# A change to a kernel

A Trainium2 kernel in raw Bass for eight cores. Each change is traced through the code before it is run; then its result is given, and at the end why.

## The inputs

From the reference program:

~~~python
kernel_name = 'mk_prb_d1_jaxref_r4_9d6eb3'
_drawn_inputs = setup_inputs
def setup_inputs(seed: int=0):
    np.random.seed(seed)
    _w = jnp.asarray
    def _L0_attn_setup():
        import jax, jax.numpy as jnp
        import numpy as np
        N_HEAD = 16
        MA_K = 0.02
        LEAKY_SLOPE = 0.02
        NEG_INF = -1000000000.0
        def _heads(t, H):
            B, T, C = t.shape
            return t.reshape(B, T, H, C // H).transpose(0, 2, 1, 3)
        key = jax.random.key(seed)
        k1, k2, k3, k4 = jax.random.split(key, 4)
        B, T, C = (2, 512, 256)
        x = jax.random.normal(k1, (B, T, C), dtype=jnp.float32)
        s = 1.0 / np.sqrt(C)
        W_attn = jax.random.normal(k2, (C, 2 * C), dtype=jnp.float32) * s
        W_k2 = jax.random.normal(k3, (C, C), dtype=jnp.float32) * s
        W_proj = jax.random.normal(k4, (C, C), dtype=jnp.float32) * s
        return {'x': x, 'W_attn': W_attn, 'W_k2': W_k2, 'W_proj': W_proj}
    _L0_attn_in = _L0_attn_setup()
    def _L0_ffn_setup():
        import jax, jax.numpy as jnp
        import numpy as np
        DIM = 256
        def _reference_tuple_inner(x, W_r, W_k, W_v, mu_r, mu_k):
            B, T, C = x.shape
            x_prev = jnp.concatenate([jnp.zeros((B, 1, C), x.dtype), x[:, :-1, :]], axis=1)
            xr = mu_r * x + (1.0 - mu_r) * x_prev
            xk = mu_k * x + (1.0 - mu_k) * x_prev
            r = jax.nn.sigmoid(jnp.einsum('btc,dc->btd', xr, W_r))
            k = jnp.einsum('btc,dc->btd', xk, W_k)
            k_act = jnp.square(jax.nn.relu(k))
            out = r * jnp.einsum('btc,dc->btd', k_act, W_v)
            new_state = x[:, -1, :]
            return (out, new_state)
        key = jax.random.key(seed)
        ks = jax.random.split(key, 6)
        B, T, C = (8, 512, DIM)
        x = jax.random.normal(ks[0], (B, T, C), dtype=jnp.float32)
        s = 1.0 / np.sqrt(C)
        W_r = jax.random.uniform(ks[1], (C, C), jnp.float32, -s, s)
        W_k = jax.random.uniform(ks[2], (C, C), jnp.float32, -s, s)
        W_v = jax.random.uniform(ks[3], (C, C), jnp.float32, -s, s)
        mu_r = jax.random.uniform(ks[4], (C,), jnp.float32)
        mu_k = jax.random.uniform(ks[5], (C,), jnp.float32)
        return {'x': x, 'W_r': W_r, 'W_k': W_k, 'W_v': W_v, 'mu_r': mu_r, 'mu_k': mu_k}
    _L0_ffn_in = _L0_ffn_setup()
    _d = {'L0_attn_x': _L0_attn_in['x'], 'L0_attn_W_attn': _L0_attn_in['W_attn'], 'L0_attn_W_k2': _L0_attn_in['W_k2'], 'L0_attn_W_proj': _L0_attn_in['W_proj'], 'L0_ffn_W_r': _L0_ffn_in['W_r'], 'L0_ffn_W_k': _L0_ffn_in['W_k'], 'L0_ffn_W_v': _L0_ffn_in['W_v'], 'L0_ffn_mu_r': _L0_ffn_in['mu_r'], 'L0_ffn_mu_k': _L0_ffn_in['mu_k']}
    _x0 = _d['L0_attn_x']
    _d['L0_attn_x'] = jax.random.normal(jax.random.fold_in(jax.random.key(seed), 1), (4, 2048, 256), dtype=_x0.dtype)
    del _x0
    return _d
def setup_inputs(seed=0):
    import zlib
    import numpy as np
    out = dict(_drawn_inputs(seed))
    spreads = {}
    factors = {'L0_attn_W_k2': 64.0,
     'L0_ffn_W_r': 8.0,
     'L0_ffn_W_k': 8.0,
     'L0_ffn_W_v': 8.0,
     'L0_ffn_mu_r': 8.0,
     'L0_ffn_mu_k': 8.0,
     'L0_attn_W_attn': 8.0,
     'L0_attn_W_proj': 6.532}
    for name, (base, spread) in spreads.items():
        noise = np.random.default_rng([zlib.crc32(name.encode()), seed]).standard_normal(out[name].shape)
        drawn = base * np.exp(spread * noise) if base else spread * noise
        out[name] = jnp.asarray(drawn.astype(out[name].dtype))
    for name, factor in factors.items():
        out[name] = (out[name] * factor).astype(out[name].dtype)
    return out
~~~

## The kernel

This version passes the check below. Parts that the changes do not touch are left out, as marked.

~~~python
import concourse.bass as bass
from concourse import mybir
from contextlib import ExitStack
FP32 = mybir.dt.float32
BF16 = mybir.dt.bfloat16
FP16 = mybir.dt.float16
INT32 = mybir.dt.int32
ALU = mybir.AluOpType
ACT = mybir.ActivationFunctionType
AX = mybir.AxisListType
CORES = 8
BATCHES = 4
SHARERS = CORES // BATCHES
T, C = 2048, 256
H = 16
D = C // H
P = 128
CB = C // P
CH = 512
TPC = CH // P
CPB = T // CH
TPB = T // P
OWN = T // SHARERS
# ... lines 24 to 26 left out
QH = 4
NQ = H // QH
# ... lines 29 to 35 left out
HALVES = 2
# ... lines 37 to 41 left out
HIDE_ROW = SH + HALVES
# ... lines 43 to 45 left out
HALF_BOUND = 2.0 ** 10
# ... lines 47 to 49 left out
SLOTS = 3
START = 16
class Scratch:
    def __init__(self, nc):
        def dram(name, shape, dt):
            return nc.dram_tensor(name, shape, dt, kind="Internal").ap()
        self.xn = dram("xn_scratch", [T + 1, C], FP32)
        self.q = dram("q_scratch", [HALVES, C, T], FP16)
        self.k = dram("k_scratch", [HALVES, C, T], FP16)
# ... lines 59 to 61 left out
class OwnInputs:
    def __init__(self, nc, ctx):
        def sb(name, shape):
            return ctx.enter_context(nc.sbuf_tensor(name, shape, FP32))
# ... lines 66 to 70 left out
        self.parity = sb("parity", [P, 2])
        self.parity_made = ctx.enter_context(nc.semaphore("parity_made"))
        self.vnext_loaded = ctx.enter_context(nc.semaphore("vnext_loaded"))
# ... lines 74 to 80 stand in the diff
        def sb(name, shape, dt=FP32):
            return ctx.enter_context(nc.sbuf_tensor(name, shape, dt))
        def sem(name):
            return ctx.enter_context(nc.semaphore(name))
        self.q = sb("qst0", [P, HP, CH], FP16)
        self.k = sb("kst0", [P, HP, CH], FP16)
        self.halfscale = sb("halfscale", [P, 2])
        self.expscale = sb("expscale", [P, 1])
        self.ident = sb("a_ident", [P, P], FP16)
        self.pick = [sb(f"pick{i}", [P, P], FP16) for i in range(2)]
        self.pick_lower = sb("pick_lower", [P, P], FP16)
        self.mask_kq = sb("mask_kq", [P, HROWS], FP16)
        self.mask_upper = sb("mask_upper", [P, HROWS], FP16)
# ... lines 94 to 96 left out
        self.hide = sb("hide", [P, 1])
        self.fill_pair = [sb("fill_before_pair", [P, 2], FP16), sb("fill_own_pair", [P, 2], FP16)]
        self.hide_pair = sb("hide_pair", [P, 2], FP16)
        self.fill_upper = sb("fill_upper", [P, 1])
        self.pmax = [sb(f"pmax{i}", [P, QH * TPC, CPB]) for i in range(2)]
        self.nmax = sb("nmax", [P, QH * TPC])
        self.npart = sb("npart", [P, HALVES, QH * TPC], FP16)
        self.mrow = [sb(f"mrow{i}", [QH * TPC, HALVES, P], FP16) for i in range(2)]
        self.sums = [sb(f"sums{i}", [P, CH], BF16) for i in range(SLOTS)]
        self.q_loaded, self.k_loaded = sem("q_loaded0"), sem("k_loaded0")
        self.steps = {name: sem(name) for name in self.STEPS}
        self.hidden_loaded = sem("hidden_loaded")
        self.scaled = sem("scaled")
        self.consts = sem("a_consts")
        self.filled = sem("filled")
        self.k_cleared, self.q_cleared = sem("k_cleared0"), sem("q_cleared0")
# ... lines 113 to 120 left out
def load_halves(sp, dst, halves, src, c, loaded):
    for e in range(SHARE):
        for i, part in enumerate(halves):
            row = HROWS * e + D * i
            rows = src[part, :, CH * c:CH * (c + 1)].rearrange("(a e d) t -> e d a t", e=SHARE, d=D)
            sp.dma_start(dst[row:row + D, :, :], rows[e]).then_inc(loaded, 16)
def project_stage(nc, ap, scr, val, first, mix, ctx_stores):
    with ExitStack() as ctx:
        def sb(name, shape, dt=FP32):
            return ctx.enter_context(nc.sbuf_tensor(name, shape, dt))
        def sem(name):
            return ctx.enter_context(nc.semaphore(name))
# ... lines 133 to 154 left out
        xn = [sb(f"xn{i}", [P, TPC, C]) for i in range(2)]
# ... lines 156 to 159 left out
        part = sb("part", [P, 4, HALVES, CH], FP16)
        ka = [sb(f"ka{i}", [P, TPC, C]) for i in range(OWN_CHUNK)]
        ka += [mix.ka[:, TPC * f:TPC * (f + 1), :] for f in range(OWN_CHUNKS)]
        rgate = sb("rgate", [P, TPC, C])
        kact = sb("kact", [P, CB, CH])
        res = sb("res", [P, TPC, C])
# ... lines 166 to 178 left out
        def step_sem(name):
            started.append(sem(name))
            return started[-1]
        def store_sem(name):
            started.append(ctx_stores.enter_context(nc.semaphore(name)))
# ... lines 184 to 230 left out
        with nc.Block() as block:
            @block.vector
            def _(dve):
# ... lines 234 to 241 left out
                def deviation(g):
# ... lines 243 to 248 left out
                    nc.vector.tensor_tensor(t1[:, some], inv[:, some], inv[:, some], ALU.mult).then_inc(chain, 1)
                    dve.wait_ge(chain, base + 3)
                    nc.vector.tensor_tensor(t2[:, some], t1[:, some], var[:, some], ALU.mult).then_inc(chain, 1)
                    dve.wait_ge(chain, base + 4)
                    nc.vector.tensor_scalar(t1[:, some], t2[:, some], -0.5, 1.5, ALU.mult, ALU.add).then_inc(chain, 1)
                    dve.wait_ge(chain, base + 5)
                    nc.vector.tensor_tensor(rstd[:, some], t1[:, some], inv[:, some], ALU.mult).then_inc(chain, 1)
                    nc.vector.tensor_copy(mean[:, some], mv[:, some, 0]).then_inc(chain, 1)
                    dve.wait_ge(chain, base + CHAIN)
                def normalise(c):
# ... lines 259 to 261 left out
                    for j in range(TPC):
                        i = TPC * c + j
                        nc.vector.tensor_scalar(xn[c % 2][:, j, :], x_all[:, i, :], mean[:, i:i + 1], rstd[:, i:i + 1],
                                                ALU.subtract, ALU.mult).then_inc(xn_done, 1)
                def half_scales():
# ... lines 267 to 297 left out
                    dve.sem_inc(first.scaled, 1)
                def shift(c):
# ... lines 300 to 305 left out
                    nc.vector.tensor_tensor(diff[:, :, :], cur[:, :, 1:CH + 1], cur[:, :, 0:CH],
                                            ALU.subtract).then_inc(diff_done, 1)
# ... lines 308 to 310 left out
                    for use, dst in ((1, xk), (0, diff)):
                        if use == 0:
                            dve.wait_ge(mixed, START + f * 4 + CB)
                        for k in range(CB):
                            nc.vector.scalar_tensor_tensor(
                                out=dst[:, k, :], in0=diff[:, k, :], scalar=mu[:, use, k:k + 1],
                                in1=cur[:, k, 0:CH], op0=ALU.mult, op1=ALU.add).then_inc(mixed, 1)
                def halves(c):
                    f = c - OWN_CHUNK
                    for m in range(4):
# ... lines 321 to 323 left out
                        nc.vector.scalar_tensor_tensor(out=part[:, m, 1, :], in0=bank[2 + m][:, :],
                                                       scalar=first.halfscale[:, m // CB:m // CB + 1],
                                                       in1=part[:, m, 0, :], op0=ALU.mult,
                                                       op1=ALU.subtract).then_inc(low_done, 1)
                        if f >= 0 and m < CB:
                            qan = mix.qa[:, m, CH * f:CH * (f + 1)]
                            nc.vector.scalar_tensor_tensor(out=qan, in0=bank[2 + m][:, :], scalar=-SCALE,
                                                           in1=qan, op0=ALU.mult, op1=ALU.max).then_inc(qan_done, 1)
                def odd_heads(f):
                    dve.wait_ge(mix.parity_made, mix.PARITY_STEPS)
                    for m in range(CB):
                        dve.wait_ge(katz_done[0], START + f * CB + m + 1)
                        nc.vector.tensor_scalar(mix.kat[1][:, m, CH * f:CH * (f + 1)], bank[6 + m][:, :],
                                                mix.parity[:, 1:2], None, ALU.mult).then_inc(katz_done[1], 1)
                def residual(c):
                    f = c - OWN_CHUNK
                    dve.wait_ge(res_stored, START + f * 16)
                    for u in range(2):
# ... lines 342 to 346 left out
                        nc.vector.tensor_tensor(out, bank[4 + u][:, :], gated, ALU.mult).then_inc(rv_done, 1)
# ... lines 348 to 372 left out
            def _(pe):
# ... lines 374 to 385 left out
                def turn_rows(c):
                    pe.wait_ge(xn_done, START + c * TPC + TPC)
# ... lines 388 to 472 left out
            def _(act):
                def copy_rows(c):
                    act.wait_ge(mixed, START + own_before(c - 1) * 4)
                    act.wait_ge(edge_done, START + own_before(c))
                    for k in range(CB):
                        act.wait_ge(xt_done, START + c * CB + k + 1)
                        nc.scalar.activation(xnt[c % 2][:, k, 1:CH + 1], bank[k][:, :],
                                             ACT.Copy).then_inc(xnt_copied, 1)
# ... lines 481 to 501 left out
                def copy_weights(i, src):
                    act.wait_ge(wt_done, i + 1)
                    nc.scalar.activation(w_ffn_t[i][:, :, :].rearrange("p k c -> p (k c)"), src[:, :],
                                         ACT.Copy).then_inc(wt_copied, 1)
# ... lines 506 to 559 left out
            def _(pool):
# ... lines 561 to 613 left out
                def make_fill():
# ... lines 615 to 634 left out
                    done(nc.gpsimd.tensor_tensor(rest[:, :], rest[:, :], first.hidden[:, :], ALU.mult))
                    done(nc.gpsimd.tensor_tensor(before[:, :], own[:, :], rest[:, :], ALU.add))
                    pairs = ((first.fill_pair[0], before), (first.fill_pair[1], own), (first.hide_pair, first.hide))
# ... lines 638 to 640 left out
                for c in range(CPB):
                    pool.wait_ge(consts, 4)
                    pool.wait_ge(xn_done, START + c * TPC + TPC)
                    pool.sem_inc(gate, 1)
                    tiles = slice(TPC * c, TPC * (c + 1))
# ... lines 646 to 648 left out
                    if c == 0:
# ... lines 650 to 652 left out
                        nc.gpsimd.memset(as_pairs(first.q[:, :, :]), 0.0).then_inc(first.q_cleared, 1)
            @block.sync
            def _(sp):
                def rows(dram, c):
                    return dram[CH * c:CH * (c + 1), :].rearrange("(j p) c -> p j c", p=P)
                for c in range(CPB):
                    tiles = slice(TPC * c, TPC * (c + 1))
# ... lines 660 to 668 left out
                for c in range(CPB):
# ... lines 670 to 672 left out
                    sp.wait_ge(xn_done, START + c * TPC + TPC)
# ... lines 674 to 677 left out
                    for m in range(4):
# ... lines 679 to 681 left out
                        sp.dma_start(dst[:, channels, ts].rearrange("s r t -> r s t"), part[:, m, :, :]
# ... lines 683 to 686 left out
                    if c == 1:
                        sp.wait_ge(part_stored, START + 64)
                        sp.wait_ge(first.k_cleared, 1)
                        sp.wait_ge(first.q_cleared, 1)
# ... lines 691 to 698 left out
class EarlierInputs:
    TILES = 2
    LOADED = 16 * 3
    def __init__(self, nc, ctx, scr, b):
        def sb(name, shape):
            return ctx.enter_context(nc.sbuf_tensor(f"{name}{b}", shape, FP32))
# ... lines 705 to 716 left out
class MixStart:
    def __init__(self, nc, ctx):
        def sb(name, shape):
            return ctx.enter_context(nc.sbuf_tensor(name, shape, FP32))
# ... lines 721 to 724 left out
        self.seen = sb("seen", [P, 1])
# ... lines 726 to 728 left out
        self.steps = {name: ctx.enter_context(nc.semaphore(name)) for name in self.STEPS}
# ... lines 730 to 734 left out
    def make(self, nc, pool, hidden):
# ... lines 736 to 739 left out
        nc.gpsimd.tensor_scalar(self.seen[:, :], hidden[:, :], -1.0, 1.0, ALU.mult, ALU.add).then_inc(self.consts, 1)
# ... lines 741 to 754 left out
        nc.gpsimd.tensor_tensor(self.own_before[:, :], own[:, :], self.seen[:, :].to_broadcast([P, H]), ALU.mult
                                ).then_inc(self.consts, 1)
        pool.wait_ge(self.consts, self.MADE)
def attention_stage(nc, ap, scr, val, first, start, mix, w_proj, w_loaded):
    BUFS = 2
    PROBS = 3
    LOADS = SHARE * len(Q_HALVES)
    PAIR = QH // SHARE
    LOWEST = -3.0e38
    cells = [(c, n) for c in range(CPB) for n in range(NQ)]
    NG = len(cells)
    blocks = [(g, j) for g, (c, _) in enumerate(cells) for j in range(TPC * (c + 1))]
# ... lines 767 to 773 stand in the diff
        c, _ = cells[g]
        def diagonal(i, h):
            if i == 1:
# ... lines 777 to 781 left out
        for i in range(TPC):
# ... lines 783 to 786 left out
        assert sum(len(unit) for unit in found) == TPC * QH * (c + 1)
        return [("unit", g, unit) for unit in found]
    BEFORE_TURN = 3
    peaks = []
    for g in range(NG):
        todo = units(g)
        if g:
            todo.insert(BEFORE_TURN, ("turn", g - 1))
        peaks += todo
    peaks.append(("turn", NG - 1))
# ... lines 797 to 802 stand in the diff
        return slice(HROWS * (h % SHARE), HROWS * (h % SHARE + 1))
    def width(g, i, seg):
        return P * (i + 1) if seg == cells[g][0] else CH
# ... lines 806 to 809 left out
    def work(c, j):
        return CH - cut(c, j) + (MASK_COLUMNS if j >= TPC * c else 0)
    def order():
        ready = [min(turn_of[g] + 1 + AFTER_TURN, len(peaks)) for g in range(NG)] + [len(peaks)]
        goal = list(ready)
        for g in range(1, NG - 1):
# ... lines 816 to 818 left out
        for b, (g, j) in enumerate(blocks):
            columns = [work(cells[g][0], i) for i in range(TPC * (cells[g][0] + 1))]
            whole = sum(columns[:len(columns) - EARLY]) if g == NG - 2 else sum(columns)
# ... lines 822 to 824 left out
            plan.append((b, range(w, upto), before))
            w = upto
        assert w == len(peaks)
# ... lines 828 to 831 left out
    steps = []
    for b, todo, before in order():
        g, j = blocks[b]
        steps += [("peak", w, 0) for w in todo[:before]]
        for x in range(3):
            if x < 2:
                steps.append(("scores", b, x))
            elif b:
                steps.append(("product", b - 1, 0))
            share = (len(todo) - before + 2 - x) // (3 - x)
            steps += [("peak", w, 0) for w in todo[before:before + share]]
            before += share
        tile = j - FIRST_EARLY
        if g == NG - 1 and 0 <= tile <= NE:
            if tile < NE:
                steps.append(("early_turn", tile, 0))
# ... lines 848 to 853 stand in the diff
            other_half = 1 - peaks[which][2][-1][1] % SHARE
        elif kind == "scores":
            first_half[which, half] = other_half
    with ExitStack() as ctx:
        def sb(name, shape, dt=FP32):
            return ctx.enter_context(nc.sbuf_tensor(name, shape, dt))
        def sem(name):
            return ctx.enter_context(nc.semaphore(name))
        qst = [first.q] + [sb(f"qst{i}", [P, HP, CH], FP16) for i in range(1, BUFS)]
        kst = [first.k] + [sb(f"kst{c}", [P, HP, CH], FP16) for c in range(1, CPB)]
        prob = [sb(f"prob{i}", [P, 2, CH]) for i in range(2 * PROBS)]
        earlier = [EarlierInputs(nc, ctx, scr, b) for b in range(EARLIER_BUFS)]
        early_den = [sb(f"early_den{i}", [P, H]) for i in range(2)]
# ... lines 867 to 872 stand in the diff
        acc = ctx.enter_context(nc.psum_tensor("acc", [P, CH], FP32))
        slot = [ctx.enter_context(nc.psum_tensor(f"slot{i}", [P, CH], FP32)) for i in range(SLOTS)]
        k_cleared = [first.k_cleared] + [sem(f"k_cleared{c}") for c in range(1, CPB)]
        q_cleared = [first.q_cleared] + [sem(f"q_cleared{c}") for c in range(1, CPB)]
        q_loaded = [first.q_loaded] + [sem(f"q_loaded{c}") for c in range(1, CPB)]
        k_loaded = [first.k_loaded] + [sem(f"k_loaded{c}") for c in range(1, CPB)]
        m_loaded = [sem(f"m_loaded{g}") for g in range(NG)]
        yt, y_stored = start.yt, start.y_stored
        steps_of = first.steps
# ... lines 882 to 887 stand in the diff
        acc_copied = steps_of["acc_copied"]
        early_turned = steps_of["early_turned"]
        early_den_done = steps_of["early_den_done"]
        early_y_done = steps_of["early_y_done"]
        early_e_done = steps_of["early_e_done"]
        early_added = steps_of["early_added"]
        early_kept = steps_of["early_kept"]
        early_summed = steps_of["early_summed"]
# ... lines 896 to 902 left out
        with nc.Block() as block:
            @block.sync
            def _(sp):
                def load(c):
                    sp.wait_ge(k_cleared[c], 1)
                    load_halves(sp, kst[c], K_HALVES, scr.k, c, k_loaded[c])
                    sp.wait_ge(q_cleared[c], 1 if c < BUFS else SHARE)
# ... lines 910 to 916 stand in the diff
                            sp.dma_start(qst[c % BUFS][row:row + 1, head:head + PAIR, :
                                                       ].rearrange("o a (i t) -> o (a i) t", t=P),
                                         mrow[g % 2][COLS // SHARE * e:COLS // SHARE * (e + 1), i, :]
                                         ).then_inc(m_loaded[g], 16)
# ... lines 921 to 937 left out
                for tile in range(EARLIER_BUFS * EarlierInputs.TILES, NE, EarlierInputs.TILES):
                    sp.wait_ge(early_added, START + tile - (EARLIER_BUFS - 1) * EarlierInputs.TILES)
# ... lines 940 to 952 stand in the diff
                                                qst[c % BUFS][rows_of(h), column(n, h), P * i:P * (i + 1)],
                                                kst[seg][rows_of(h), column(n, h), 0:wd], start=True, stop=True)
                    last.then_inc(peak_scored, 1)
# ... lines 956 to 963 stand in the diff
                    last.then_inc(peak_scored, 1)
                def scores(b, half):
# ... lines 966 to 969 left out
                    diag = j >= TPC * c
                    if j == 0 and half == 0:
                        pe.wait_ge(m_loaded[g], ROWS_STORED)
                    pe.wait_ge(exp_done, START + 2 * b + half - 1)
                    halves = (first_half[b, half], 1 - first_half[b, half])
                    for e in halves:
                        h = 2 * half + e
                        keys = kst[j // TPC][rows_of(h), column(n, h), P * (j % TPC):P * (j % TPC + 1)]
                        last = nc.tensor.matmul(score[half][:, e, 0:wd], keys,
                                                qst[c % BUFS][rows_of(h), column(n, h), t0:CH],
                                                start=True, stop=not diag)
                    if diag:
                        for part in range(2):
                            for e in halves:
                                rows, queries = rows_of(e), slice(HROWS * part, HROWS * (part + 1))
                                last = nc.tensor.matmul(score[half][:, e, queries], first.pick[part][rows, :],
                                                        first.mask_kq[rows, :], start=False, stop=(part == 1))
                    last.then_inc(scored, 1)
                def product(b):
# ... lines 989 to 991 left out
                    pe.wait_ge(exp_done, START + 2 * b + 2)
                    if b == 0:
                        pe.wait_ge(acc_cleared, 1)
                    if j == 0:
                        pe.wait_ge(acc_copied, START + g)
                    for h in range(QH):
                        p = prob[(2 * b + h // 2) % (2 * PROBS)]
                        last = nc.tensor.matmul(acc[PAD * h:PAD * h + VW, cut(c, j):CH],
                                                val[:, j, VW * (QH * n + h):VW * (QH * n + h + 1)],
                                                p[:, h % 2, 0:wd], start=(j == 0), stop=(j == TPC * (c + 1) - 1))
                    last.then_inc(pv_done, 1)
# ... lines 1003 to 1009 stand in the diff
                    for q in range(NQ):
                        last = nc.tensor.transpose(slot[j % 2][:, P * q:P * (q + 1)],
                                                   x.yraw[:, q, P * i:P * (i + 1)], start.ident[:, :])
                    last.then_inc(early_turned, 1)
                def early_add(j):
# ... lines 1015 to 1017 left out
                    for k in range(CB):
                        last = nc.tensor.matmul(slot[2][:, P * k:P * (k + 1)], x.ka[:, i, P * k:P * (k + 1)],
                                                early_e[j % 2][:, P * k:P * (k + 1)], start=True, stop=True)
                    last.then_inc(early_added, 1)
                for kind, which, half in steps:
                    if kind == "peak":
                        turn(which) if peaks[which][0] == "turn" else peak(which)
                    elif kind == "scores":
                        scores(which, half)
                    elif kind == "product":
                        product(which)
                    elif kind == "early_turn":
                        early_turn(which)
                    else:
                        early_add(which)
            @block.gpsimd
# ... lines 1034 to 1040 stand in the diff
                    if c:
# ... lines 1042 to 1051 stand in the diff
                    pool.wait_ge(early_y_done, START + j + 1)
# ... lines 1053 to 1070 stand in the diff
                    act.wait_ge(pv_done, START + first_block[g + 1])
                    c, n = cells[g]
                    if c < OWN_CHUNK:
                        act.wait_ge(y_stored[g % 2], g // 2 * 16)
                        dst = yt[g % 2][:, :]
# ... lines 1076 to 1081 stand in the diff
                act.wait_ge(first.scaled, 1)
                act.reg_load(by, first.expscale[0:1, 0:1].bitcast(INT32))
                for c in range(1, CPB):
# ... lines 1085 to 1090 stand in the diff
                    for half in range(2):
# ... lines 1092 to 1097 stand in the diff
            @block.vector
            def _(dve):
# ... lines 1100 to 1106 stand in the diff
                        column_of = TPC * (PAIR * (h % SHARE) + h // SHARE) + i
                        src, dst = slot[w % SLOTS][:, at:at + wd], pmax[g % 2][:, column_of, seg:seg + 1]
                        if seg == cells[g][0]:
                            dve.sem_inc(gate, 1)
                            last = nc.vector.tensor_tensor_reduce(out=sums[w % SLOTS][:, at:at + wd], in0=src,
                                                                  in1=mask_qk[:, CH - wd:CH],
                                                                  scale=1.0, scalar=LOWEST, op0=ALU.add, op1=ALU.max,
                                                                  accum_out=dst)
                        else:
# ... lines 1116 to 1141 stand in the diff
                    nc.vector.reciprocal(early_den[j % 2][:, :], sums_of[:, :, D]).then_inc(early_den_done, 1)
                    dve.wait_ge(early_den_done, START + j + 1)
                    dve.wait_ge(early_e_done, START + j - 1)
                    nc.vector.tensor_tensor(early_y[j % 2][:, :, :], sums_of[:, :, 0:D],
                                            early_den[j % 2][:, :].unsqueeze(2).to_broadcast([P, H, D]),
                                            ALU.mult).then_inc(early_y_done, 1)
                def early_keep(j):
# ... lines 1149 to 1152 left out
                    nc.vector.tensor_tensor(dst[:, :].rearrange("p (h d) -> p h d", d=D),
                                            slot[2][:, 0:C].rearrange("p (h d) -> p h d", d=D),
                                            start.own_before[:, :].unsqueeze(2).to_broadcast([P, H, D]),
                                            ALU.mult).then_inc(early_kept, 1)
                    if j:
                        dve.wait_ge(early_kept, START + j + 1)
                        dve.wait_ge(early_summed, START + j - 1)
                        nc.vector.tensor_tensor(start.state[:, :], start.state[:, :], added[j % 2][:, :],
# ... lines 1161 to 1169 stand in the diff
                for j in range(NE):
                    early_attention(j)
                    if j:
                        early_keep(j - 1)
                early_keep(NE - 1)
def mix_stage(nc, ap, scr, start, mix, w_proj, w_loaded):
# ... lines 1176 to 1182 left out
    with ExitStack() as ctx:
        def sb(name, shape, dt=FP32):
            return ctx.enter_context(nc.sbuf_tensor(name, shape, dt))
        def sem(name):
            return ctx.enter_context(nc.semaphore(name))
# ... lines 1188 to 1192 left out
        am = [sb(f"am{i}", [P, NQ, QH, P]) for i in range(2)]
# ... lines 1194 to 1196 left out
        abank = [ctx.enter_context(nc.psum_tensor(f"abank{i}", [P, QH, P], FP32)) for i in range(NQ)]
# ... lines 1198 to 1201 left out
        steps = start.steps
# ... lines 1203 to 1218 left out
        with nc.Block() as block:
            @block.sync
            def _(sp):
# ... lines 1222 to 1225 left out
            def _(pe):
                def span(k):
                    return slice(P * k, P * (k + 1))
                def turn(k):
# ... lines 1230 to 1234 left out
                def inner(k):
                    pe.wait_ge(am_done, START + k * NQ)
                    for h in sorted(range(H), key=lambda h: place(h)[::-1]):
# ... lines 1238 to 1241 left out
                        if i == QH - 1:
# ... lines 1243 to 1283 left out
                turn(0)
                inner(0)
                inner(1)
                for k in range(NT):
# ... lines 1288 to 1290 left out
                    if k + 1 < NT:
                        turn(k + 1)
# ... lines 1293 to 1297 left out
            def _(pool):
# ... lines 1299 to 1301 left out
                def error(k):
# ... lines 1303 to 1306 left out
                    nc.gpsimd.tensor_tensor(e[k % 2][:, :, :].rearrange("p a (b x) -> p (a b) x", x=EW)[:, :, 0:D],
                                            y[k % 2][:, :, :],
                                            mix.vnext[:, k, :].rearrange("p (h d) -> p h d", d=D),
                                            ALU.subtract).then_inc(e_done, 1)
# ... lines 1311 to 1320 left out
            def _(act):
# ... lines 1322 to 1336 left out
            def _(dve):
                def attention(k):
# ... lines 1339 to 1344 left out
                    nc.vector.tensor_tensor(y[k % 2][:, :, :], sums[:, :, 0:D],
                                            den[k % 2][:, :].unsqueeze(2).to_broadcast([P, H, D]),
                                            ALU.mult).then_inc(y_done, 1)
                def masks(k, some):
                    dve.wait_ge(o_done, START + k - 1)
                    for a in some:
                        dve.wait_ge(a_done, START + k * NQ + a + 1)
                        nc.vector.tensor_tensor(am[k % 2][:, a, :, :], abank[a][:, :, :],
                                                strict[:, :].unsqueeze(1).to_broadcast([P, QH, P]),
                                                ALU.mult).then_inc(am_done, 1)
                def own_blocks(k):
                    dve.wait_ge(s_done, START + k + 1)
                    dve.wait_ge(state_done, START + k - 1)
                    nc.vector.tensor_tensor(snew[k % 2][:, :].rearrange("p (h d) -> p h d", d=D),
                                            kbank[:, C:2 * C].rearrange("p (h d) -> p h d", d=D),
                                            own[:, :].unsqueeze(2).to_broadcast([P, H, D]),
                                            ALU.mult).then_inc(snew_done, 1)
# ... lines 1362 to 1395 left out
def kernel(L0_attn_x, L0_attn_W_attn, L0_attn_W_k2, L0_attn_W_proj, L0_ffn_W_r, L0_ffn_W_k, L0_ffn_W_v,
# ... lines 1397 to 1403 left out
    for core in range(CORES):
# ... lines 1405 to 1411 left out
    args = [nc.dram_tensor(name, a.shape, FP32, kind="ExternalInput").ap() for name, a in each[0].items()]
    args.append(nc.dram_tensor("out", (OWN, C), FP32, kind="ExternalOutput").ap())
# ... lines 1414 to 1417 left out
~~~

## The check

Each version is built for the chip and then run in the instruction-level simulator with its race detector on. The run must end, and the outputs must be finite and agree with the reference within bounds. A version can fail by a data race, a semaphore race, a deadlock, NaN or inf, wrong values, a read of memory that it has not written, or a refusal by the build. The simulator fills memory that was never written with NaN and refuses most reads of bytes that still belong to an earlier tile. The race detector takes semaphore waits and drains, with what follows from them, as order. Queue order serves between TensorE's matmuls and transposes, except in the row-tile case below; on another engine it does not order a compute instruction's write after an earlier compute instruction's read, whatever the distance. It also counts as data races, when nothing orders them, two engines on one PSUM bank and 32-partition quadrant, reads included; two matmuls from different row tiles of one tiling mode into one bank and quadrant; and two Pool instructions in which different Q7 cores both read or both write the same 16 partitions, the cores being counted from each operand's start partition. A wait on an engine's compute instruction covers its earlier compute instructions. Most reads of SBUF or PSUM bytes last written under another tensor's name are refused, padding included.

## Change 1, to the kernel above

~~~diff
--- before.py
+++ after.py
@@ -74,7 +74,7 @@
     PARITY_STEPS = 1 + MBLOCKS + 1
 class FirstChunk:
     STEPS = (
-        "peak_scored", "peak_read", "nmax_done", "scored", "exp_done", "pv_done", "acc_copied", "early_turned",
+        "peak_scored", "peak_read", "nmax_done", "npart_done", "rows_kept", "scored", "exp_done", "pv_done", "acc_copied", "early_turned",
         "early_den_done", "early_y_done", "early_e_done", "early_added", "early_kept", "early_summed")
     MASK_STEPS = 7 + 2 + 5 + 2 + 1 + 5 + 4
     def __init__(self, nc, ctx):
@@ -767,7 +767,7 @@
     first_block = [blocks.index((g, 0)) for g in range(NG)] + [len(blocks)]
     COLS = QH * TPC
     ROWS_STORED = 16 * HALVES * SHARE
-    NEGATE = 3
+    PARTS = 3
     def cut(c, j):
         return max(0, P * (j - TPC * c))
     def units(g):
@@ -797,6 +797,9 @@
     last_unit = {item[1]: w for w, item in enumerate(peaks) if item[0] == "unit"}
     first_unit = {item[1]: w for w, item in reversed(list(enumerate(peaks))) if item[0] == "unit"}
     turn_of = {item[1]: w for w, item in enumerate(peaks) if item[0] == "turn"}
+    units_to = []
+    for item in peaks:
+        units_to.append((units_to[-1] if units_to else 0) + (item[0] == "unit"))
     def column(n, h):
         return PAIR * n + h // SHARE
     def rows_of(h):
@@ -848,6 +851,12 @@
             if tile:
                 steps.append(("early_add", tile - 1, 0))
     steps.append(("product", len(blocks) - 1, 0))
+    turns_behind, part = {}, -1
+    for kind, which, _ in steps:
+        if kind == "scores":
+            part += 1
+        elif kind == "peak" and peaks[which][0] == "turn":
+            turns_behind.setdefault(part, []).append(which)
     other_half, first_half = 1, {}
     for kind, which, half in steps:
         if kind == "peak" and peaks[which][0] == "unit":
@@ -867,6 +876,7 @@
         early_y = [sb(f"early_y{i}", [P, H, D]) for i in range(2)]
         early_e = [sb(f"early_e{i}", [P, C]) for i in range(2)]
         added = [sb(f"added{i}", [P, C]) for i in range(2)]
+        scaled = sb("scaled", [P, QH * TPC])
         pmax, nmax, npart, mrow, sums = first.pmax, first.nmax, first.npart, first.mrow, first.sums
         ident, mask_qk = first.ident, first.mask_qk
         score = [ctx.enter_context(nc.psum_tensor(f"score{i}", [P, 2, CH], FP32)) for i in range(2)]
@@ -882,6 +892,8 @@
         peak_scored = steps_of["peak_scored"]
         peak_read = steps_of["peak_read"]
         nmax_done = steps_of["nmax_done"]
+        npart_done = steps_of["npart_done"]
+        rows_kept = steps_of["rows_kept"]
         scored = steps_of["scored"]
         exp_done = steps_of["exp_done"]
         pv_done = steps_of["pv_done"]
@@ -910,7 +922,7 @@
                     load_halves(sp, qst[c % BUFS], Q_HALVES, scr.q, c, q_loaded[c])
                 def rows(g):
                     c, n = cells[g]
-                    sp.wait_ge(peak_read, START + turn_of[g] + 1)
+                    sp.wait_ge(rows_kept, START + g + 1)
                     for e in range(SHARE):
                         for i in range(HALVES):
                             row, head = HROWS * e + SH + i, PAIR * n
@@ -940,13 +952,20 @@
                     earlier_of(tile)[0].load(sp, tile)
             @block.tensor
             def _(pe):
+                def wait_slot(w):
+                    if w < SLOTS:
+                        return
+                    if peaks[w - SLOTS][0] == "turn":
+                        pe.wait_ge(rows_kept, START + peaks[w - SLOTS][1] + 1)
+                    else:
+                        pe.wait_ge(peak_read, START + units_to[w - SLOTS])
                 def peak(w):
                     _, g, unit = peaks[w]
                     c, n = cells[g]
                     if w == first_unit[g] and n == 0:
                         pe.wait_ge(q_loaded[c], 16 * LOADS)
                         pe.wait_ge(k_loaded[c], 16 * LOADS)
-                    pe.wait_ge(peak_read, START + w - SLOTS + 1)
+                    wait_slot(w)
                     for i, h, seg, at in unit:
                         wd = width(g, i, seg)
                         last = nc.tensor.matmul(slot[w % SLOTS][:, at:at + wd],
@@ -956,8 +975,8 @@
                 def turn(w):
                     g = peaks[w][1]
                     dst = slot[w % SLOTS][:, :].bitcast(FP16)
-                    pe.wait_ge(peak_read, START + w - SLOTS + 1)
-                    pe.wait_ge(nmax_done, START + (g + 1) * NEGATE)
+                    wait_slot(w)
+                    pe.wait_ge(npart_done, START + (g + 1) * PARTS)
                     pe.sem_inc(gate, 1)
                     for i in range(HALVES):
                         last = nc.tensor.transpose(dst[0:COLS, P * i:P * (i + 1)], npart[:, i, :], ident[:, :])
@@ -1003,7 +1022,8 @@
                 def early_turn(j):
                     x, use, i = earlier_of(j)
                     if j == 0:
-                        pe.wait_ge(peak_read, START + len(peaks))
+                        pe.wait_ge(peak_read, START + units_to[-1])
+                        pe.wait_ge(rows_kept, START + NG)
                         pe.wait_ge(start.consts, MixStart.MADE)
                     pe.wait_ge(x.loaded, EarlierInputs.LOADED * (use + 1))
                     pe.wait_ge(early_y_done, START + j - 1)
@@ -1034,7 +1054,7 @@
             def _(pool):
                 first.wait_stores(pool)
                 nc.gpsimd.memset(as_pairs(qst[1][:, :, :]), 0.0).then_inc(q_cleared[1], 1)
-                def hide(c, e):
+                def hide(c, e, parts_before):
                     assert c + BUFS >= OWN_CHUNK
                     pool.wait_ge(pv_done, START + first_block[NQ * (c + 1)])
                     pool.wait_ge(q_cleared[1], 1)
@@ -1042,10 +1062,12 @@
                         pool.wait_ge(q_cleared[c + BUFS - 1], SHARE)
                     if e:
                         pool.wait_ge(q_cleared[c + BUFS], e)
+                    pool.wait_ge(npart_done, START + PARTS * parts_before)
                     rows = slice(HROWS * e + HIDE_FROM, HROWS * (e + 1))
                     nc.gpsimd.tensor_copy(as_pairs(qst[c % BUFS][rows, :, :]),
                                           first.hide_pair[rows, :].bitcast(FP32).to_broadcast(
                                               [HROWS // 2, HP * CH // 2])).then_inc(q_cleared[c + BUFS], 1)
+                    pool.wait_ge(q_cleared[c + BUFS], e + 1)
                 def early_error(j):
                     x, use, i = earlier_of(j)
                     pool.wait_ge(x.loaded, EarlierInputs.LOADED * (use + 1))
@@ -1053,18 +1075,35 @@
                     pool.wait_ge(early_added, START + j - 1)
                     nc.gpsimd.tensor_tensor(early_e[j % 2][:, :], early_y[j % 2][:, :, :].rearrange("p h d -> p (h d)"),
                                             x.vnext[:, i, :], ALU.subtract).then_inc(early_e_done, 1)
+                def parts_of(g):
+                    pool.wait_ge(nmax_done, START + g + 1)
+                    if g:
+                        pool.wait_ge(peak_scored, START + turn_of[g - 1] + 1)
+                    nc.gpsimd.tensor_scalar(npart[:, 0, :], nmax[:, :], 1.0 / HALF_BOUND, None, ALU.mult
+                                            ).then_inc(npart_done, 1)
+                    nc.gpsimd.tensor_scalar(scaled[:, :], nmax[:, :], 1.0 / HALF_BOUND, None, ALU.mult
+                                            ).then_inc(npart_done, 1)
+                    pool.wait_ge(npart_done, START + g * PARTS + 2)
+                    nc.gpsimd.tensor_tensor(npart[:, 1, :], scaled[:, :], npart[:, 0, :], ALU.subtract
+                                            ).then_inc(npart_done, 1)
                 start.make(nc, pool, first.hidden)
+                pool.wait_ge(q_cleared[1], 1)
+                parts_of(0)
+                parts_of(1)
                 for g, (c, n) in enumerate(cells):
+                    if g + 2 < NG:
+                        parts_of(g + 2)
                     if g == NG - 1:
+                        pool.wait_ge(npart_done, START + PARTS * NG)
                         for j in range(NE):
                             early_error(j)
                     if c < OWN_CHUNK:
                         pool.wait_ge(acc_copied, START + g + 1)
                         pool.dma_start(scr.y[n, :, CH * c:CH * (c + 1)], yt[g % 2][:, :]).then_inc(y_stored[g % 2], 16)
                     if n == NQ - 1 and c + BUFS < CPB:
-                        hide(c, 0)
+                        hide(c, 0, min(g + 3, NG))
                     if n == 0 and 0 <= c - 1 < CPB - BUFS:
-                        hide(c - 1, 1)
+                        hide(c - 1, 1, min(g + 3, NG))
             @block.scalar
             def _(act):
                 def copy_sums(g):
@@ -1076,6 +1115,14 @@
                     else:
                         dst = mix.yraw[:, n, CH * (c - OWN_CHUNK):CH * (c - OWN_CHUNK + 1)]
                     nc.scalar.activation(dst, acc[:, :], ACT.Copy).then_inc(acc_copied, 1)
+                def keep_rows(w):
+                    g = peaks[w][1]
+                    act.wait_ge(peak_scored, START + w + 1)
+                    if g >= 2:
+                        act.wait_ge(m_loaded[g - 2], ROWS_STORED)
+                    nc.scalar.activation(mrow[g % 2][:, :, :].rearrange("p s t -> p (s t)"),
+                                         slot[w % SLOTS][:, :].bitcast(FP16)[0:COLS, 0:HALVES * P], ACT.Copy
+                                         ).then_inc(rows_kept, 1)
                 first.wait_stores(act)
                 nc.scalar.activation(yt[1][:, 0:1], first.hidden[:, :], ACT.Exp, scale=0.0).then_inc(table_there, 1)
                 by = act.alloc_register("by_expscale")
@@ -1085,6 +1132,8 @@
                     nc.scalar.activation(as_pairs(kst[c][:, :, :]),
                                          first.fill_keys(c).to_broadcast([P, HP * CH // 2]), ACT.Copy
                                          ).then_inc(k_cleared[c], 1)
+                for w in turns_behind.get(-1, []):
+                    keep_rows(w)
                 for b, (g, j) in enumerate(blocks):
                     wd = CH - cut(cells[g][0], j)
                     act.wait_ge(pv_done, START + b - PROBS + 1)
@@ -1092,6 +1141,8 @@
                         act.wait_ge(scored, START + 2 * b + half + 1)
                         nc.scalar.activation(prob[(2 * b + half) % (2 * PROBS)][:, :, 0:wd], score[half][:, :, 0:wd],
                                              ACT.Exp, scale=by).then_inc(exp_done, 1)
+                        for w in turns_behind.get(2 * b + half, []):
+                            keep_rows(w)
                     if g and j == 0:
                         copy_sums(g - 1)
                 copy_sums(NG - 1)
@@ -1100,7 +1151,7 @@
                 def reduce(w):
                     _, g, unit = peaks[w]
                     if w == first_unit[g] and g >= 2:
-                        dve.wait_ge(nmax_done, START + (g - 1) * NEGATE)
+                        dve.wait_ge(nmax_done, START + g - 1)
                     dve.wait_ge(peak_scored, START + w + 1)
                     for i, h, seg, at in unit:
                         wd = width(g, i, seg)
@@ -1116,26 +1167,11 @@
                             last = nc.vector.tensor_reduce(dst, src, AX.X, ALU.max)
                     last.then_inc(peak_read, 1)
                 def negate(g):
-                    dve.wait_ge(peak_read, START + last_unit[g] + 1)
+                    dve.wait_ge(peak_read, START + units_to[last_unit[g]])
                     if g:
-                        dve.wait_ge(peak_scored, START + turn_of[g - 1] + 1)
+                        dve.wait_ge(npart_done, START + g * PARTS)
                     nc.vector.tensor_reduce(nmax[:, :], pmax[g % 2][:, :, 0:cells[g][0] + 1], AX.X, ALU.max,
                                             negate=True).then_inc(nmax_done, 1)
-                    dve.wait_ge(nmax_done, START + g * NEGATE + 1)
-                    nc.vector.tensor_scalar(npart[:, 0, :], nmax[:, :], 1.0 / HALF_BOUND, None, ALU.mult
-                                            ).then_inc(nmax_done, 1)
-                    dve.wait_ge(nmax_done, START + g * NEGATE + 2)
-                    nc.vector.scalar_tensor_tensor(out=npart[:, 1, :], in0=nmax[:, :], scalar=1.0 / HALF_BOUND,
-                                                   in1=npart[:, 0, :], op0=ALU.mult, op1=ALU.subtract
-                                                   ).then_inc(nmax_done, 1)
-                def keep_rows(w):
-                    g = peaks[w][1]
-                    dve.wait_ge(peak_scored, START + w + 1)
-                    if g >= 2:
-                        dve.wait_ge(m_loaded[g - 2], ROWS_STORED)
-                    nc.vector.tensor_copy(mrow[g % 2][:, :, :].rearrange("p s t -> p (s t)"),
-                                          slot[w % SLOTS][:, :].bitcast(FP16)[0:COLS, 0:HALVES * P]
-                                          ).then_inc(peak_read, 1)
                 def early_attention(j):
                     sums_of = slot[j % 2][:, :].rearrange("p (h w) -> p h w", w=PAD)
                     dve.wait_ge(early_turned, START + j + 1)
@@ -1161,9 +1197,7 @@
                                                 ALU.add).then_inc(early_summed, 1)
                 nc.vector.memset(acc[:, :], 0.0).then_inc(acc_cleared, 1)
                 for w in range(len(peaks)):
-                    if peaks[w][0] == "turn":
-                        keep_rows(w)
-                    else:
+                    if peaks[w][0] == "unit":
                         reduce(w)
                         if w == last_unit[peaks[w][1]]:
                             negate(peaks[w][1])
~~~

### Trace

1. Hunks in order.
   - `STEPS` gains `npart_done` and `rows_kept`.
   - `NEGATE = 3` becomes `PARTS = 3`.
   - `units_to` is a running count of units in `peaks`.
   - `turns_behind` maps a scores part (-1 before the first) to the turns issued behind it.
   - New SBUF tensor `scaled`, [128, 16] fp32, 64 bytes a partition, and two semaphore aliases.
   - SP `rows(g)` waits on `rows_kept`.
   - PE gets `wait_slot`; `turn` waits on `npart_done`; `early_turn(0)` waits on both counters.
   - Pool: `hide` gains waits before and after; `parts_of` makes `npart`; the loop runs it two groups ahead.
   - ACT: `keep_rows` moves here, writing `mrow` from `slot`.
   - DVE: `negate` keeps one instruction, and `keep_rows` leaves.

2. Counters. `peak_read` is now incremented by units only. With units at w = 0, 1, 2, `units_to[2]` is 3. Peak w=3 calls `wait_slot(3)` and waits `START + units_to[0]`, START+1, so slot 0 has been read. If w-3 is a turn of group g, the wait is `rows_kept` at START+g+1; `keep_rows` increments once per turn, in order of g. Every peak, turns included, still increments `peak_scored`, so `START + w + 1` stays right for DVE, ACT and Pool. `negate(g)` waits `units_to[last_unit[g]]`, which counts all units through that one. `reduce` for g=2 waits `nmax_done` START+1, which is `negate(0)`, the reader of `pmax[0]`. These counts agree.

3. Are the new semaphores raised to START? `self.steps = {name: sem(name) for name in self.STEPS}` creates them; the lines that raise them are left out. The existing members are all used with START, and the new names join the same tuple; no printed line treats a member by name.

4. `nmax`: does a DVE write meet a Pool read? `negate(g)` waits `npart_done` START+3g for g≥1, so all three Pool instructions of group g-1 are complete. `parts_of(g)` waits `nmax_done` START+g+1. Both directions are closed by semaphores. The removed waits at `g * NEGATE + 1` and `+ 2` went with the removed DVE instructions.

5. `npart` and `scaled` on Pool. The first two instructions of `parts_of(g)` write `npart[:, 0, :]` and `scaled`; the third waits 3g+2 and reads both. Can group g's writes of `scaled` overtake the third instruction's read in group g-1? Queue order would not serve. But `parts_of(g)` waits for `negate(g)`, which waited for `npart_done` START+3g, after that read. The chain Pool, DVE, Pool orders it. The transposes of turn g-1 read `npart`; `peak_scored` at `turn_of[g-1] + 1` covers them. Turn g waits 3(g+1). No unordered access remains.

6. Pool cores. The `hide` rows begin at `HROWS * e + HIDE_FROM`, so its cores are counted from another start partition than those of `parts_of`, which begins at 0. The Trainium skill's GPSIMD page says consecutive Pool instructions are no barrier between cores. `hide` in iteration g=3 runs after `parts_of(5)`, six groups, and waits 3*min(6,16)=18: all of them. g=4 gives 7 groups and 21; g=7 and g=8 give 10 and 11. The trailing `q_cleared[c + BUFS]` wait at e+1 protects the next `parts_of`. Before `parts_of(0)`, `start.make` ends on `MADE` and `q_cleared[1]` is waited for. Early errors follow 3*16=48. Closed.

7. `mrow` and the slot on ACT. `keep_rows(w)` waits for the turn's `peak_scored`, and for g≥2 `m_loaded[g-2]` at `ROWS_STORED`, so the DMAs out of `mrow[g % 2]` are done. SP waits START+g+1 on `rows_kept` before reading. The ACT source is a 16-partition fp16 view of PSUM; the Trainium skill's PSUM page allows ScalarE reads of any dtype at element alignment. Output is SBUF fp16, and fp16 through fp32 is exact. Each slot is one 2 KiB bank and PE's next write waits `rows_kept`, so no bank meeting follows.

8. `sums[w % SLOTS]` when w-3 is a turn: the earlier writer is w-6. Turn w-3 waited `peak_read` for w-6 before issue, and peak w follows, so the order holds.

9. ACT order against PE. Part p means the p-th scores call. PE emits scores p, then turns, then scores p+1; ACT runs exp p, then the `keep_rows` of that part. Turn 0 must precede block 0, since its rows are needed through `m_loaded[0]`, and falls in part -1, before the ACT loop. Scores p waits for exps through p-2 only, and exp p-2 comes before the `keep_rows` of parts p-1 and p. A peak waiting `rows_kept` waits for an earlier turn, whose exp needs only earlier scores. No cycle here.

10. Can `copy_sums(g-1)` cause one? In the first block of group g it comes after the `keep_rows` of part 2b+1. In the chunks with `c < OWN_CHUNK`, Pool iteration t-3 sends y and waits `copy_sums(t-3)` before `parts_of(t)`. There a turn t≥g+2 in that first block would close a cycle. `ready[g+1]` calls only for turn g+1 by the end of group g, and turn g+2 is a whole group's units later. The lines adjusting `goal` are left out, so a longer lead cannot be excluded; the printed start, `goal = list(ready)`, has a one-group lead. With that lead turn g+1 in group g needs `parts_of(g+1)`, which sits in iteration g-1, behind at most `copy_sums(g-2)` one group earlier. It is free.

11. `hide` and SP. `load(2)` waits for `hide(0, 1)`, now behind `parts_of(6)`, which needs units of group 6, computed by the end of group 5, so `m_loaded[5]`. In the kernel before the change the y store of group 4 already needed `copy_sums(4)` in group 5's first block, so `rows(5)` must precede `load(2)`. For `load(3)`, `hide(1, 1)` at g=8 has no y store, and now needs `parts_of(10)`, hence `rows(9)`. If SP placed `load(3)` between `rows(8)` and `rows(9)`, it would hang. The SP loop is left out; a loop uniform in c puts loads after `rows` of n≥1, as chunk 1 demands, and then `rows(9)` precedes it. Units of group 10 do not need chunk 3.

12. DVE `negate(g)` now waits for `parts_of(g-1)`, in iteration g-3 behind at most `copy_sums(g-4)` or a `hide` of that age. With a lead of one group, group g's units run during g-1, long after. At the start, `parts_of(0)` to `parts_of(2)` precede any y wait. At the end, iteration 13 issues `parts_of(15)`, before group 15 and the early errors.

13. `early_turn(0)` waits `units_to[-1]` and `rows_kept` START+16, so slots 0 to 2 are free. Both counts are reached before tile `FIRST_EARLY` of the last group.

14. Values and operands. `npart[:, 0]` is fp16(nmax/1024); `scaled` holds the fp32 product by a power of two; their difference is rounded to fp16, the same residual as the removed `scalar_tensor_tensor`. All Pool operands are SBUF, so Pool's lack of PSUM access is not touched. The tensor name "scaled" repeats a semaphore's name; whether the builder shares one name space is not printed. The 64 bytes of growth are small.

15. Forecast: the reuse of `scaled` and `nmax` is the riskiest new access, closed by `dve.wait_ge(npart_done, START + g * PARTS)`. What remains is a hang through the left-out peak schedule or SP loop, possible but unsupported by a printed line. A pass is the likelier result.

Verdict before the run: it passes the check (chance of passing: 77 in 100).

### Result

The version passed the check. It also gave the right result on a Trainium2 chip.

## Why change 1 passed

A near version failed with a data race:

~~~text
RaceCondition: Serialization hazard (Pool instruction with Q7 core 2 reading SBUF partitions 32-47 then Pool instruction with Q7 core 0 reading SBUF partitions 32-47): the earlier instruction is Pool instruction #91 and engine Pool is only synchronized with Pool instructions through #90 when the current instruction issues; two Q7 cores both reading, or both writing, the same 16 SBUF partitions at the same time can corrupt data and hang the Pool engine (seen on trn2 hardware). Make the Pool engine wait for the earlier instruction's completion before it issues the current one.
Earlier instruction:
[cut]
~~~

From that version to this one:

~~~diff
--- before.py
+++ after.py
@@ -1055,5 +1055,5 @@
                 first.wait_stores(pool)
                 nc.gpsimd.memset(as_pairs(qst[1][:, :, :]), 0.0).then_inc(q_cleared[1], 1)
-                def hide(c, e):
+                def hide(c, e, parts_before):
                     assert c + BUFS >= OWN_CHUNK
                     pool.wait_ge(pv_done, START + first_block[NQ * (c + 1)])
@@ -1063,8 +1063,10 @@
                     if e:
                         pool.wait_ge(q_cleared[c + BUFS], e)
+                    pool.wait_ge(npart_done, START + PARTS * parts_before)
                     rows = slice(HROWS * e + HIDE_FROM, HROWS * (e + 1))
                     nc.gpsimd.tensor_copy(as_pairs(qst[c % BUFS][rows, :, :]),
                                           first.hide_pair[rows, :].bitcast(FP32).to_broadcast(
                                               [HROWS // 2, HP * CH // 2])).then_inc(q_cleared[c + BUFS], 1)
+                    pool.wait_ge(q_cleared[c + BUFS], e + 1)
                 def early_error(j):
                     x, use, i = earlier_of(j)
@@ -1086,4 +1088,5 @@
                                             ).then_inc(npart_done, 1)
                 start.make(nc, pool, first.hidden)
+                pool.wait_ge(q_cleared[1], 1)
                 parts_of(0)
                 parts_of(1)
@@ -1092,4 +1095,5 @@
                         parts_of(g + 2)
                     if g == NG - 1:
+                        pool.wait_ge(npart_done, START + PARTS * NG)
                         for j in range(NE):
                             early_error(j)
@@ -1098,7 +1102,7 @@
                         pool.dma_start(scr.y[n, :, CH * c:CH * (c + 1)], yt[g % 2][:, :]).then_inc(y_stored[g % 2], 16)
                     if n == NQ - 1 and c + BUFS < CPB:
-                        hide(c, 0)
+                        hide(c, 0, min(g + 3, NG))
                     if n == 0 and 0 <= c - 1 < CPB - BUFS:
-                        hide(c - 1, 1)
+                        hide(c - 1, 1, min(g + 3, NG))
             @block.scalar
             def _(act):
~~~

The easiest place to break was the new Pool work of `parts_of` beside `hide`. `parts_of` runs over whole tiles from partition 0, while `hide` works on `rows = slice(HROWS * e + HIDE_FROM, HROWS * (e + 1))`. Pool cores are counted from each operand's start partition, as the check states, so the two divide the same partitions differently. Two cores both reading, or both writing, the same 16 partitions is the hazard that the message names, and Pool's queue order does not remove it.

The near version failed on such a pair: core 2 reading partitions 32-47, then core 0 reading them. Core 2 fits an operand starting at partition 0, core 0 one starting at 32. The cut message does not name the two instructions, but the code does. The added waits stand only around the copy in `hide`, before `parts_of(0)` and before the early errors, and of the Pool work there only the copy in `hide` starts away from partition 0. That copy already waited for the memset, and the early errors come after the last `hide`, so the earlier instruction belongs to `parts_of`. "Only synchronized ... through #90" fits its third instruction, which waits for the two before it.

The passing version puts `pool.wait_ge(npart_done, START + PARTS * parts_before)` ahead of the copy. `parts_before` is `min(g + 3, NG)`, which counts every group issued by then: 6 groups, count 18, at g=3; 11 groups, count 33, at g=8. For the opposite order, `pool.wait_ge(q_cleared[c + BUFS], e + 1)` follows the copy. The other two added waits, on `q_cleared[1]` before `parts_of(0)` and on `START + PARTS * NG` before the early errors, stand between instructions whose printed operands all start at partition 0, so the pair in the message does not turn on them.

The trace in hindsight. The forecast was right. Step 6 decided it: its 6, 7, 10 and 11 groups follow from `min(g + 3, NG)`, its counts 18 and 21 from three increments a group, and it closes both orders of `hide` and `parts_of`. Steps 4 and 5 correctly close `nmax`, `npart` and `scaled` through `npart_done` and `nmax_done`. Step 9 is too narrow where it says that a turn's exp "needs only earlier scores": the exps of block b also wait for `pv_done` at `START + b - PROBS + 1`, the products through block b-3. PE issues those products earlier too, so its conclusion stands. 

Step 3 rested on left-out lines that raise the semaphores, step 10 on the left-out `goal` adjustment, step 11 on the left-out SP loop and step 12 on the same one-group lead. Step 14 left open the shared name "scaled". The pass settles these doubts for this schedule: no hang arose, and the name was accepted. The hang feared in steps 10, 11 and 15 is absent from the passing version.

To carry over. When work moves to Pool, compare each new instruction's start partition with those of its Pool neighbours, and look for a completion wait in both orders where different cores would read, or write, the same 16 partitions.
